# A change to a kernel

A Trainium2 kernel in raw Bass for eight cores. Each change is traced through the code before it is run; then its result is given, and at the end why.

## The inputs

From the reference program:

~~~python
kernel_name = 'mk_vit_tower_d1_tok_img768_r4_8f8e4e'
~~~

The reference program's inputs, by name, type and shape, before any split over the cores:

~~~text
x: float32 [64, 3, 224, 224]
L0_tok_W: float32 [192, 768]
L0_tok_b: float32 [192]
L0_attn_qkv_w: float32 [576, 192]
L0_attn_proj_w: float32 [192, 192]
L0_attn_proj_b: float32 [192]
L0_attn_rpe_w: float32 [16, 8]
L0_ffn_w_fc_sh: float32 [192, 192]
L0_ffn_w_proj_sh: float32 [192, 192]
L0_ffn_w1: float32 [8, 192, 192]
L0_ffn_w2: float32 [8, 192, 192]
L0_ffn_router_w: float32 [8, 192]
L0_ffn_balance_bias: float32 [8]
~~~

## The kernel

This version passes the check below. Parts that the changes do not touch are left out, as marked.

~~~python
import numpy as np
import concourse.bass as bass
from concourse import mybir
from concourse.alu_op_type import AluOpType as ALU
from contextlib import ExitStack
CORES = 8
IMAGES, CHANNELS, SIDE = 64, 3, 224
GRID = 14
PATCH = SIDE // GRID
TOKENS = GRID * GRID
C = 192
HEADS = 12
HD = C // HEADS
EXPERTS = 8
EPS = 1e-5
PAIRS = IMAGES // 2 // CORES
HALF = TOKENS // 2
TILES = 4
PT = 2 * TOKENS
KX = CHANNELS * PATCH * PATCH // 128
CLO = 128
CHI = C - CLO
CD = C + CHI
SLOT = 32
GROUPS = HEADS // 4
NEAR = 3
VD = C + HEADS * NEAR
HID = (EXPERTS + 1) * C
HT = (HID + 127) // 128
RT = EXPERTS * C // 128
SHARED = HT - RT
SHARED_ORDER = [*reversed(range(RT, HT))]
LAST_ROWS = HID - 128 * (HT - 1)
UNITS = 2 * HEADS // 2
OGROUPS = 2 * GROUPS
PROB_BUFS = 2
# ... lines 37 to 39 left out
ALL_UNITS = PAIRS * UNITS
HEADS_IN_ALL = 2 * ALL_UNITS
SCORES, PROBT, OUT = 3, 3, 4
# ... lines 43 to 66 stand in the diff
    at = np.stack(np.meshgrid(np.arange(GRID), np.arange(GRID), indexing="ij"), -1).reshape(-1, 2).astype(np.float64)
    far = np.round(np.sqrt(((at[:, None] - at[None]) ** 2).sum(-1)))
# ... lines 69 to 77 left out
def planned(table, S):
    return [(f, n) for f in reversed(range(PAIRS)) for n in table.get(S - UNITS * (f + 1), ())]
def qk_due(S):
    if S == 0:
        return [(0, GROUPS - 1)]
    return [((S - at) // UNITS + 1, g) for g, at in enumerate(QK_AT)
            if (S - at) % UNITS == 0 and 1 <= (S - at) // UNITS + 1 < PAIRS]
def tiles_due(S, part):
# ... lines 86 to 97 stand in the diff
def shared_by_parts(S, part):
    uses = [(("fc", f, i), True, True) for f, i in tiles_due(S, part)]
    uses += [(("y", f, group, b), not second, second) for f, group, b, second in chunks_due(S, part)]
    if (S, part) in PATCHES_AT:
# ... lines 102 to 104 left out
def ring_uses(S, part):
    p, s = divmod(S, UNITS)
    f, q = p - 1, p + 1
    keys = []
    if 0 <= f < PAIRS:
# ... lines 110 to 116 stand in the diff
            keys.append(("v", p, 1))
        if q < PAIRS and s == XT_AT:
# ... lines 119 to 123 left out
def bank_plan():
    bank_of, before, last = {}, {}, {}
# ... lines 126 to 141 left out
    for S in range(SLOTS):
# ... lines 143 to 149 left out
                if closes:
                    closed[bank_of[key]] = count
# ... lines 152 to 158 stand in the diff
    return next(group for group, tiles in enumerate(PASS_TILES) if SHARED + i in tiles)
def vit_kernel(nc, a, out):
# ... lines 161 to 166 left out
    with ctx:
        def sb(name, shape, dt=f32):
            return ctx.enter_context(nc.sbuf_tensor(name, shape, dt))
# ... lines 170 to 178 left out
        w_fc = sb("w_fc", [128, 2, 2, HT * 128], f32r)
        w_out = sb("w_out", [128, HT, C])
        b_rt = sb("b_rt", [HALF, TILES, EXPERTS])
        masks = sb("masks", [HALF, 2, NEAR, TOKENS], mybir.dt.uint8)
# ... lines 183 to 195 stand in the diff
        xt = sb("xt", [128, 3, PT], f32r)
        x2t = sb("x2t", [128, 3, PT], f32r)
# ... lines 198 to 204 left out
        inv_sum = sb("inv_sum", [HALF, TILES, HEADS])
# ... lines 206 to 216 left out
        late_gates = sb("late_gates", [128, RT - EARLY_GATES, PT])
        hid = sb("hid", [128, RT + SHARED, PT])
        high = sb("high", [128, PT], f32r)
# ... lines 220 to 233 stand in the diff
        q_high = k[:, 1]
        bank = [ctx.enter_context(nc.psum_tensor(f"bank{i}", [128, 512], f32)) for i in range(8)]
        def at(*use):
            return bank[BANK_OF[use]]
# ... lines 238 to 241 left out
        warm_in, constants_set = sem("warm_in"), sem("constants_set")
        weights_split, qk_w_split, qk_w_ready, bias_w_ready, bias_w_in = (
# ... lines 244 to 252 stand in the diff
        scores_ready, biased, max_ready, probs_ready = (
            sem("scores_ready"), sem("biased"), sem("max_ready"), sem("probs_ready"))
# ... lines 255 to 257 left out
        inv_ready, inv_wide_in, inv_spread, o_normed = sem("inv_ready"), sem("inv_wide_in"), sem("inv_spread"), sem("o_normed")
        proj_ready, h2_ready = sem("proj_ready"), sem("h2_ready")
        x2t_ready, x2t_high_in, x2t_in, logits_in, logits_ready, exp_ready = (
            sem("x2t_ready"), sem("x2t_high_in"), sem("x2t_in"), sem("logits_in"), sem("logits_ready"), sem("exp_ready"))
        routing = sem("routing")
        comb_ready, combt_ready, combt_in = sem("comb_ready"), sem("combt_ready"), sem("combt_in")
# ... lines 264 to 266 left out
        fc_ready, r_ready, squared, hid_by_pool, hid_by_vector = (
# ... lines 268 to 287 left out
        def emptied(engine, use):
# ... lines 289 to 319 left out
            elif by_vector(*n):
                engine.wait_ge(hid_by_vector, RT * n[0] + n[1] + 1 - relus(n[0], n[1] + 1))
            else:
                engine.wait_ge(r_ready, relus(n[0], n[1] + 1))
        def hidden_done(engine, n):
            f, i = divmod(n, RT)
            if by_vector(f, i):
                engine.wait_ge(hid_by_vector, n + 1 - relus(f, i + 1))
            else:
                engine.wait_ge(hid_by_pool, relus(f, i + 1))
        def hid_free(engine, f, group):
            if f:
                engine.wait_ge(y_ready, PASSES * (f - 1) + 2 * group + 2)
        def rows_of(j):
            return 128 if j < HT - 1 else LAST_ROWS
        block = ctx.enter_context(nc.Block())
        @block.sync
        def _(sp):
# ... lines 338 to 353 left out
            sp.wait_ge(bias_w_ready, 2)
            load(late_loads, late_w_in)
            for q in range(2, PAIRS):
                load_x(q)
            def load_gates(f):
                sp.wait_ge(combt_in, f + 1)
                if f:
                    sp.wait_ge(hid_by_pool, RT * f)
                def rows_from(e, rows):
                    return comb_t[e:128:EXPERTS, :].unsqueeze(1).to_broadcast([COPIES, rows // COPIES, PT])
                for n in range(EXPERTS // 2):
                    e, i = 2 * n, 3 * n
                    sp.dma_start(gates(i), rows_from(e, 128)).then_inc(gates_in[n], 16)
                    sp.dma_start(gates(i + 1)[0:64], rows_from(e, 64)).then_inc(gates_in[n], 16)
                    sp.dma_start(gates(i + 1)[64:128], rows_from(e + 1, 64)).then_inc(gates_in[n], 16)
                    sp.dma_start(gates(i + 2), rows_from(e + 1, 128)).then_inc(gates_in[n], 16)
# ... lines 370 to 378 left out
            sp.wait_ge(y_stored, 2 * 16 * PAIRS)
        @block.gpsimd
        def _(pool):
            pool.memset(minus_half[:], -0.5).then_inc(constants_set, 1)
# ... lines 383 to 391 stand in the diff
                tiles = h[:, q, 2 * b:2 * b + 2, :]
                pool.tensor_tensor(tiles, tiles, b_tok[:].to_broadcast([HALF, 2, C]), ALU.add).then_inc(h_ready, 1)
            def proj_bias(q):
                pool.wait_ge(xn_ready[0], q + 1)
                pool.wait_ge(late_w_in, 16 * len(late_loads))
                pool.tensor_tensor(h[:, q], h[:, q], b_proj[:].to_broadcast([HALF, TILES, C]), ALU.add).then_inc(h_pb_ready, 1)
            def v_low(q, b):
                pool.wait_ge(v_high_in, 2 * q + b + 1)
                for e in range(4):
                    at = v[:, 2 * b:2 * b + 2, e::4, :]
# ... lines 402 to 406 left out
            def fc_low(j):
                cols = slice(j * 128, (j + 1) * 128)
                pool.wait_ge(fc_high_ready, j + 1)
                pool.tensor_tensor(w_fc[:, 1, :, cols], fc_raw[:, :, cols], plain(w_fc[:, 0, :, cols]),
                                   ALU.subtract).then_inc(fc_low_ready, 1)
            def shared_square(f, n):
# ... lines 413 to 424 stand in the diff
            def low_probs(U, jt):
# ... lines 426 to 428 left out
                if jt == 1:
                    pool.tensor_tensor(probs_th[:, U % 2, jt, :], probs_t[:, jt, :],
                                       one[:].to_broadcast([HALF, PT]), ALU.mult).then_inc(probs_high_ready, 1)
# ... lines 432 to 438 stand in the diff
            v_low(0, 0)
# ... lines 440 to 458 stand in the diff
                    token_bias(*H_RAW_AT[S])
# ... lines 460 to 469 left out
        def _(act):
            def fc_high(j):
                cols = slice(j * 128, (j + 1) * 128)
                act.wait_ge(fc_w_in, 16)
                nc.scalar.copy(w_fc[:, 0, :, cols], fc_raw[:, :, cols]).then_inc(fc_high_ready, 1)
            def h_raw(q, b):
# ... lines 476 to 481 stand in the diff
                for c in range(2):
                    act.wait_ge(xt_ready, 2 * q + c + 1)
                    nc.scalar.copy(xt[:, 0, :] if c == 0 else high[:], at("xt", q, c)[:, 0:PT]).then_inc(xt_high_in, 1)
            def x2t_out(f):
                act.wait_ge(xt_in, 2 * min(f + 2, PAIRS))
                for c in range(2):
                    act.wait_ge(x2t_ready, 2 * f + c + 1)
                    nc.scalar.copy(x2t[:, 0, :] if c == 0 else high[:], at("x2t", f, c)[:, 0:PT]).then_inc(x2t_high_in, 1)
            def qk_high(q, g):
# ... lines 491 to 493 left out
                nc.scalar.activation(k[:, 0, g, :], at("qk", q, g, 1)[:, 0:PT], ACT.Identity,
                                     bias=k_far[:, 0:1]).then_inc(qk_high_in, 1)
# ... lines 496 to 507 left out
            def exponentials(U, e):
# ... lines 509 to 513 left out
                for half in range(2):
                    last = nc.scalar.activation(
                        probs[:, U % PROB_BUFS, e, half, :], scores[0:HALF, half * TOKENS:(half + 1) * TOKENS], ACT.Exp,
                        bias=neg_max[:, U % PROB_BUFS, e, half:half + 1],
                        accum_out=prob_sum[:, pair % 2, 2 * img + half, 2 * hp + e:2 * hp + e + 1])
                last.then_inc(probs_ready, 1)
            def inv_widened(f):
# ... lines 521 to 527 stand in the diff
                    if U >= 2:
                        act.wait_ge(pv_done, U - 1)
                    nc.scalar.copy(probs_th[:, U % 2, jt, :], bank[PROBT][0:HALF, 0:PT])
                if U >= 1:
                    act.wait_ge(probs_low_ready, 2 * (U - 1) + jt + 1)
                nc.scalar.copy(probs_t[:, jt, :], bank[PROBT][0:HALF, 0:PT]).then_inc(probst_in, 1)
            def o_out(U):
                pair, img, hp = unit(U)
                act.wait_ge(pv_done, U + 1)
                if pair:
                    act.wait_ge(proj_ready, 2 * pair)
                nc.scalar.copy(o[:, hp // 2, img * TOKENS:(img + 1) * TOKENS], bank[OUT][:, 0:TOKENS]).then_inc(o_in, 1)
            def shared_out(f):
                hid_free(act, f, 0)
                for n in range(SHARED):
                    rows = rows_of(SHARED_ORDER[n])
                    act.wait_ge(shared_ready, SHARED * f + n + 1)
                    if n == 0:
                        if f:
                            act.wait_ge(hid_by_pool, RT * f)
                        nc.scalar.copy(logits_t, at("shared", f, n)[LAST_ROWS:LAST_ROWS + EXPERTS, 0:PT]).then_inc(logits_in, 1)
                    nc.scalar.activation(hid[0:rows, RT + n, :], at("shared", f, n)[0:rows, 0:PT],
                                         ACT.Relu).then_inc(shared_relu, 1)
            def tile_out(f, i):
                if by_vector(f, i):
                    return
# ... lines 554 to 561 stand in the diff
            v_out(0, 0)
            for S in range(SLOTS):
                p, s = divmod(S, UNITS)
                f, q = p - 1, p + 1
# ... lines 566 to 581 stand in the diff
                    probst_out(S - 1, 1)
                if S in H_RAW_AT:
                    h_raw(*H_RAW_AT[S])
                if chain and s == X2T_AT:
# ... lines 586 to 595 stand in the diff
                        for gates_sem in gates_in:
                            act.wait_ge(gates_sem, 4 * 16 * f)
                    nc.scalar.copy(comb_t[:], at("combt", f)[:, 0:PT]).then_inc(combt_in, 1)
# ... lines 599 to 611 left out
        def _(dve):
# ... lines 613 to 627 left out
            def value_weights():
                for c in range(2):
                    dve.wait_ge(bias_w_ready, c + 1)
                    nc.vector.tensor_copy(w_vd_in[:, c, C:VD], at("bw", c)[:, 0:HEADS * NEAR]).then_inc(bias_w_in, 1)
# ... lines 632 to 634 left out
                nc.vector.tensor_tensor(w_vd[:, 1], w_vd_in, plain(w_vd[:, 0]), ALU.subtract).then_inc(bias_w_in, 1)
            def statistics(which, src, b):
# ... lines 637 to 666 stand in the diff
                return nc.vector.scalar_tensor_tensor(out=out_ap, in0=plain(high), scalar=low_rows[0:rows, which:which + 1],
                                                      in1=value, op0=ALU.mult, op1=ALU.add)
            def h_from(b):
                dve.wait_ge(tok_ready, 2 * b + 2)
                nc.vector.tensor_tensor(
                    h[:, 0, 2 * b:2 * b + 2, :], at("tok", 0, b)[0:HALF, 0:2 * C].rearrange("q (t c) -> q t c", t=2),
                    b_tok[:].to_broadcast([HALF, 2, C]), ALU.add).then_inc(first_h_ready, 1)
# ... lines 674 to 704 left out
            def row_max(U, e):
# ... lines 706 to 708 left out
                nc.vector.tensor_reduce(neg_max[:, U % PROB_BUFS, e, :],
                                        at("scores", 2 * U + e)[0:HALF, 0:PT].rearrange("q (i t) -> q i t", i=2), AX.X, ALU.max,
                                        negate=True).then_inc(max_ready, 1)
            def o_norm(f, g):
# ... lines 713 to 725 stand in the diff
                dve.wait_ge(x2t_high_in, 2 * f + 2)
                stack(x2t[:, 2, :], high[:], at("x2t", f, 1)[:, 0:PT], LOW_CHI).then_inc(x2t_in, 1)
# ... lines 728 to 761 left out
            def gated_square(f, i):
                value, tile = at("fc", f, i)[:, 0:PT], hid[:, i, :]
                dve.wait_ge(fc_ready, RT * f + i + 1)
                dve.wait_ge(gates_in[i // 3], 4 * 16 * (f + 1))
                hid_free(dve, f, group_of(i))
                nc.vector.scalar_tensor_tensor(out=tile, in0=value, scalar=0.0, in1=gates(i),
                                               op0=ALU.max, op1=ALU.mult).then_inc(gated_ready, 1)
                dve.wait_ge(gated_ready, RT * f + i + 1 - relus(f, i + 1))
                nc.vector.tensor_tensor(tile, value, tile, ALU.mult).then_inc(hid_by_vector, 1)
            def pass_added(f, group, b):
                rows = h[:, f, 2 * b:2 * b + 2, :]
                dve.wait_ge(y_ready, PASSES * f + 2 * group + b + 1)
                if group:
                    dve.wait_ge(y_in, PASSES * f + 2 * group + b - 1)
                last = group == len(PASS_TILES) - 1
                if last and f:
                    dve.wait_ge(y_stored, 2 * 16 * f)
                nc.vector.tensor_tensor(y[:, 2 * b:2 * b + 2, :] if last else rows,
                                        at("y", f, group, b)[0:HALF, 0:2 * C].rearrange("q (t c) -> q t c", t=2),
                                        rows, ALU.add).then_inc(y_in, 1)
            def last_y_out():
                f = PAIRS - 1
                dve.wait_ge(y_stored, 2 * 16 * f)
                for b in range(2):
                    dve.wait_ge(y_ready, PASSES * f + b + 1)
                    nc.vector.tensor_tensor(y[:, 2 * b:2 * b + 2, :],
                                            at("last y", b)[0:HALF, 0:2 * C].rearrange("q (t c) -> q t c", t=2),
                                            h[:, f, 2 * b:2 * b + 2, :], ALU.add).then_inc(y_in, 1)
# ... lines 790 to 793 left out
            statistics(0, h[:, 0], 0)
# ... lines 795 to 804 stand in the diff
            qk_low(0, 0)
            qk_weights(2)
            dve.wait_ge(masks_ready, 2)
            for S in range(SLOTS):
                p, s = divmod(S, UNITS)
                f, q = p - 1, p + 1
                chain = 0 <= f < PAIRS
# ... lines 812 to 814 left out
                if chain and s == INV_AT:
                    dve.wait_ge(probs_ready, 2 * UNITS * (f + 1))
                    nc.vector.reciprocal(inv_sum[:], prob_sum[:, f % 2]).then_inc(inv_ready, 1)
# ... lines 818 to 821 left out
                if chain and s == INV_AT + 1:
# ... lines 823 to 843 stand in the diff
                if chain and s == INV_LAST_AT + 1:
                    o_norm(f, 2)
                if q < PAIRS and s == LN1_AT:
# ... lines 847 to 855 stand in the diff
            last_y_out()
        @block.tensor
        def _(pe):
            def taken(*use):
                if BEFORE[use]:
                    emptied(pe, BEFORE[use])
                return at(*use)
            def bias_weights():
                pe.wait_ge(weights_split, 2)
                for c in range(2):
                    to = taken("bw", c)
# ... lines 867 to 884 left out
            def patch_products(q, t):
                pe.wait_ge(x_in[t], 16 * q + 16)
                to = taken("tok", q, t // 2) if t % 2 == 0 else at("tok", q, t // 2)
# ... lines 888 to 894 left out
            def qk_products(q, g):
                if g == 0:
                    pe.wait_ge(xt_in, 2 * q + 2)
                if q == 0:
                    pe.wait_ge(qk_w_ready, g + 1)
                for i in range(2):
                    cols = slice((i * GROUPS + g) * 128, (i * GROUPS + g + 1) * 128)
                    channels(taken("qk", q, g, i)[:, 0:PT], lambda part, c: w_qk[:, part, c, cols],
                             lambda n: xt[:, n, :], False).then_inc(qk_ready, 1)
            def v_products(q, b):
                to = taken("v", q, b)
                for t in (2 * b, 2 * b + 1):
                    last = channels(to[0:HALF, (t % 2) * VD:(t % 2 + 1) * VD], lambda part, c: w_vd[:, part, c],
                                    lambda n: xt[:, n, t * HALF:(t + 1) * HALF], True)
                last.then_inc(v_ready, 1)
            def scores(U, e):
                pair, img, hp = unit(U)
                to = taken("scores", 2 * U + e)
# ... lines 913 to 917 left out
                for half in range(2):
                    part = to[0:HALF, half * TOKENS:(half + 1) * TOKENS]
                    rows = slice(img * TOKENS + half * HALF, img * TOKENS + (half + 1) * HALF)
# ... lines 921 to 934 left out
            def values(U):
                pair, img, hp = unit(U)
                pe.wait_ge(probs_low_ready, 2 * U + 2)
                if hp == 0:
                    pe.wait_ge(v_in, 2 * pair + img + 1)
                to = taken("out", U // 2) if hp % 2 == 0 else at("out", U // 2)
                terms = [(e, jt, part) for e in range(2) for jt in range(2) for part in (probs_th, probs_tl)]
                for i, (e, jt, part) in enumerate(terms):
                    last = nc.tensor.matmul(to[:, 0:TOKENS], v[:, 2 * img + jt, 2 * hp + e, :],
                                            part[:, U % 2, jt, e * TOKENS:(e + 1) * TOKENS],
                                            start=hp % 2 == 0 and i == 0, stop=hp % 2 == 1 and i == len(terms) - 1)
                last.then_inc(pv_done, 1)
            def inverse_spread(f, g):
                pe.wait_ge(inv_wide_in, f + 1)
# ... lines 949 to 955 stand in the diff
                to = taken("proj", f, b)
# ... lines 957 to 971 left out
            def logits_transposed(f):
                pe.wait_ge(logits_in, f + 1)
                to = taken("logits", f)
                for t in range(TILES):
                    last = nc.tensor.matmul(to[0:HALF, t * EXPERTS:(t + 1) * EXPERTS],
                                            logits_t[:, t * HALF:(t + 1) * HALF],
                                            ident[LAST_ROWS:LAST_ROWS + EXPERTS, LAST_ROWS:LAST_ROWS + EXPERTS],
                                            start=True, stop=True)
                last.then_inc(logits_ready, 1)
# ... lines 981 to 989 left out
            def second_operands(f, n):
                shared = n < SHARED
                j = SHARED_ORDER[n] if shared else n - SHARED
                rows = rows_of(j)
                if shared:
                    pe.wait_ge(shared_hid, SHARED * f + n + 1)
                else:
                    hidden_done(pe, RT * f + j)
                return hid[0:rows, RT + n if shared else j, :], w_out[0:rows, j, :]
            def second_chunk(f, group, b, second):
                to = at("y", f, group, b) if second else taken("y", f, group, b)
                t = 2 * b + second
                for i, n in enumerate(PASS_TILES[group]):
                    tile, weights = second_operands(f, n)
                    last = nc.tensor.matmul(to[0:HALF, second * C:(second + 1) * C], tile[:, t * HALF:(t + 1) * HALF], weights,
# ... lines 1005 to 1023 stand in the diff
                f, q = p - 1, p + 1
                if 0 <= f < PAIRS:
                    if s == INV_AT:
# ... lines 1027 to 1032 left out
                    if s == X2T_AT:
                        pe.wait_ge(xn_ready[1], f + 1)
# ... lines 1035 to 1042 stand in the diff
                    v_products(p, 1)
                if q < PAIRS and s == XT_AT:
# ... lines 1045 to 1065 left out
            for S in range(SLOTS):
                if S + 1 < ALL_UNITS:
                    scores(S + 1, 0)
                if 0 <= S - 1 < ALL_UNITS:
# ... lines 1070 to 1075 stand in the diff
                    second_chunk(*chunk)
                if (S, 0) in PATCHES_AT:
                    patch_products(*PATCHES_AT[S, 0])
                if S + 1 < ALL_UNITS:
# ... lines 1080 to 1087 stand in the diff
                for chunk in chunks_due(S, 1):
# ... lines 1089 to 1096 stand in the diff
        return np.ascontiguousarray(np.stack([w[:CLO], np.concatenate([w[CLO:], w[CLO:]])], 1))
    r = {}
# ... lines 1099 to 1115 left out
    proj = np.zeros((GROUPS, 4, SLOT, C), f)
# ... lines 1117 to 1150 left out
~~~

## The check

Each version is built for the chip and then run in the instruction-level simulator with its race detector on. The run must end, and the outputs must be finite and agree with the reference within bounds. A version can fail by a data race, a semaphore race, a deadlock, NaN or inf, wrong values, a read of memory that it has not written, or a refusal by the build. The simulator fills memory that was never written with NaN and refuses most reads of bytes that still belong to an earlier tile.

## Change 1, to the kernel above

~~~diff
--- before.py
+++ after.py
@@ -43,24 +43,26 @@
 RING, WIDE_RING, WIDE_FROM = (5, 6, 7), (5, 6, 7, 2, 3, 4), ALL_UNITS + 3
 Y_LAST = (0, 1)
 VALUE_LAG = 2
-INV_AT, INV_LAST_AT, PROJ_AT, X2T_AT, HIDDEN_AT, LOGITS_AT, COMB_AT = 0, 1, 3, 5, 6, 7, 8
-TILES_AT = {(9, 0): (0,), (10, 0): (1, 2), (11, 0): (3, 4), (12, 0): (5,), (12, 1): (6,), (13, 0): (7,), (13, 1): (8,),
-            (14, 0): (9,), (15, 0): (10,), (16, 0): (11,)}
-GATING_LAG, SECOND_LAG = 2, 2
-VECTOR_TILES = (0, 2, 4, 6, 8, 9, 11)
+INV_AT, INV_LAST_AT, PROJ_AT, X2T_AT, HIDDEN_AT, LOGITS_AT, COMB_AT = 0, 1, 3, 4, 5, 6, 7
+TILES_AT = {(6, 0): (0,), (6, 1): (1,), (7, 0): (2, 3), (7, 1): (4,), (8, 0): (5,), (9, 0): (6, 7), (10, 0): (8,), (11, 0): (9,),
+            (12, 0): (10,), (12, 1): (11,)}
+SQUARED_AT = {7: (0, 1), 8: (2, 3, 4), 9: (5,), 10: (6, 7), 11: (8,), 12: (9,), 13: (10, 11)}
+GATED_AT = {9: (0, 1), 10: (2, 3), 11: (4, 5), 12: (6, 7), 13: (8,), 14: (9, 10), 15: (11,)}
+VECTOR_TILES = ((), (), (10, 11), (1, 3, 5, 7, 9, 10, 11))
 PASS_TILES = ((0, 1, 2, 3, 4), (5, 6, 7, 8), (9, 10, 11, 12, 13))
-CHUNKS_AT = {(14, 1): ((0, 0, 0),), (16, 0): ((0, 0, 1),), (16, 1): ((0, 1, 0),), (17, 0): ((0, 1, 1),),
-             (17, 1): ((1, 0, 0),), (18, 0): ((1, 0, 1),), (19, 0): ((1, 1, 0), (1, 1, 1)),
-             (19, 1): ((2, 0, 0),), (20, 0): ((2, 0, 1),), (20, 1): ((2, 1, 0),), (21, 0): ((2, 1, 1),)}
-ADDED_AT = {16: (0, 0), 17: (0, 1), 18: (1, 0), 19: (1, 1), 20: (2, 0), 21: (2, 1)}
+CHUNKS_AT = {(11, 0): ((0, 0, 0),), (12, 0): ((0, 0, 1),), (13, 0): ((0, 1, 0),), (13, 1): ((0, 1, 1),),
+             (14, 0): ((1, 0, 0), (1, 0, 1)), (14, 1): ((1, 1, 0),), (15, 0): ((1, 1, 1),),
+             (16, 0): ((2, 0, 0), (2, 0, 1)), (16, 1): ((2, 1, 0),), (17, 0): ((2, 1, 1),)}
+ADDED_FIRST_AT = {14: (0, 1)}
+ADDED_AT = {12: (0, 0), 14: (1, 0), 15: (1, 1), 16: (2, 0), 17: (2, 1)}
 PASSES = 2 * len(PASS_TILES)
-LAST_SECOND_AT = {11: (0, 1, 2), 12: (3, 4), 13: (5, 6), 14: (7, 8), 15: (9, 10), 16: (11, 12), 17: (13,)}
-SLOTS = PAIRS * UNITS + max(LAST_SECOND_AT) + 1
-LN1_AT, XN_AT, XT_AT, PROJ_BIAS_AT = 3, 6, 6, 5
+LAST_SECOND_AT = {8: (0, 1), 11: (2, 3), 12: (4, 5, 6), 13: (7, 8, 9), 14: (10, 11, 12, 13)}
+SLOTS = PAIRS * UNITS + 18
+LN1_AT, XN_AT, XT_AT, PROJ_BIAS_AT = 5, 6, 6, 6
 QK_AT, V_AT = (9, 10, 11), (8, 2)
-PATCHES_AT = {(0, 0): (1, 0), (1, 0): (1, 1), (1, 1): (1, 2), (2, 0): (1, 3), (3, 0): (2, 0), (3, 1): (2, 1), (4, 0): (2, 2),
-              (4, 1): (2, 3), (5, 1): (3, 0), (6, 0): (3, 1), (7, 0): (3, 2), (7, 1): (3, 3)}
-H_RAW_AT = {1: (1, 0), 2: (1, 1), 3: (2, 0), 4: (2, 1), 6: (3, 0), 7: (3, 1)}
+PATCHES_AT = {(0, 0): (1, 0), (1, 0): (1, 1), (2, 0): (1, 2), (3, 0): (1, 3), (4, 0): (2, 0), (5, 0): (2, 1), (6, 0): (2, 2),
+              (7, 0): (2, 3), (12, 0): (3, 0), (13, 0): (3, 1), (14, 0): (3, 2), (16, 0): (3, 3)}
+H_RAW_AT = {1: (1, 0), 3: (1, 1), 5: (2, 0), 7: (2, 1), 13: (3, 0), 16: (3, 1)}
 LOW_CHI, LOW_HD = range(2)
 def buckets():
     alpha, beta, gamma = 1.9, 3.8, 15.2
@@ -86,12 +88,14 @@
     return [(f, i) for f in reversed(range(PAIRS)) for i in TILES_AT.get((S - UNITS * (f + 1), part), ())]
 def all_tiles_due(S):
     return tiles_due(S, 0) + tiles_due(S, 1)
-def gating_due(S):
-    return [(f, i) for f, i in all_tiles_due(S - GATING_LAG) if f < PAIRS - 1] + [(f, i) for f, i in all_tiles_due(S) if f == PAIRS - 1]
+def squared_due(S):
+    return planned(SQUARED_AT, S)
+def gated_due(S):
+    return planned(GATED_AT, S)
 def chunks_due(S, part):
     return [(f, *chunk) for f in range(PAIRS - 1) for chunk in CHUNKS_AT.get((S - UNITS * (f + 1), part), ())]
-def added_due(S):
-    due = [(f, *ADDED_AT[S - UNITS * (f + 1)]) for f in range(PAIRS - 1) if S - UNITS * (f + 1) in ADDED_AT]
+def added_due(table, S):
+    due = [(f, *table[S - UNITS * (f + 1)]) for f in range(PAIRS - 1) if S - UNITS * (f + 1) in table]
     return due[0] if due else None
 def last_seconds_due(S):
     return [n for f, n in planned(LAST_SECOND_AT, S) if f == PAIRS - 1]
@@ -110,7 +114,7 @@
         chain = {(INV_AT, 1): [("inv", f, 0), ("inv", f, 1)], (INV_LAST_AT, 1): [("inv", f, 2)],
                  (PROJ_AT, 0): [("proj", f, 0)], (PROJ_AT, 1): [("proj", f, 1)],
                  (X2T_AT, 1): [("x2t", f, 0), ("x2t", f, 1)], (HIDDEN_AT, 1): [("shared", f, n) for n in range(SHARED)],
-                 (LOGITS_AT, 1): [("logits", f)], (COMB_AT, 1): [("combt", f)]}
+                 (LOGITS_AT, 0): [("logits", f)], (COMB_AT, 1): [("combt", f)]}
         keys += chain.get((s, part), [])
     if part:
         if p < PAIRS and s == V_AT[1]:
@@ -152,7 +156,7 @@
     return bank_of, before
 BANK_OF, BEFORE = bank_plan()
 def by_vector(f, i):
-    return f == PAIRS - 1 and i in VECTOR_TILES
+    return i in VECTOR_TILES[f]
 def relus(f, i):
     return sum(not by_vector(g, n) for g in range(f + 1) for n in range(i if g == f else RT))
 def group_of(i):
@@ -183,13 +187,15 @@
         ident = sb("ident", [128, 128])
         low_rows = sb("low_rows", [128, 2])
         expert_no = sb("expert_no", [HALF, TILES, EXPERTS])
-        minus_half = sb("minus_half", [HALF, TILES])
         one = sb("one", [HALF, 1])
         x = sb("x", [128, TILES, KX, HALF])
         h = sb("h", [HALF, PAIRS, TILES, C])
         stats = sb("stats", [HALF, 2, TILES, 6])
         moments = sb("moments", [HALF, 2, TILES, 2])
         var_eps = sb("var_eps", [HALF, 2, TILES])
+        minus_mean = sb("minus_mean", [HALF, 2, TILES])
+        neg_mean = sb("neg_mean", [HALF, 2, TILES])
+        minus_half = sb("minus_half", [HALF, TILES])
         rstd = sb("rstd", [HALF, 2, TILES])
         act_warm = sb("act_warm", [HALF, 1])
         xn = sb("xn", [HALF, TILES, CD])
@@ -220,14 +226,17 @@
         spacer = sb("spacer", [HALF, 1])
         probs = probs_rows[0:HALF]
         y = x[:].rearrange("q t k c -> q (t k c)")[0:HALF, 0:TILES * C].rearrange("q (t c) -> q t c", t=TILES)
-        inv_wide = x[:].rearrange("q t k c -> q (t k c)")[0:HALF, TILES * C:TILES * C + TILES * HEADS * SLOT].rearrange(
-            "q (t n d) -> q t n d", t=TILES, n=HEADS)
+        early_inv, late_inv = [ap.rearrange("q (t n d) -> q t n d", t=TILES, n=HEADS) for ap in (
+            hid[0:HALF].rearrange("q j t -> q (j t)")[:, 0:TILES * HEADS * SLOT],
+            x[:].rearrange("q t k c -> q (t k c)")[0:HALF, TILES * C:TILES * C + TILES * HEADS * SLOT])]
         early_gates = w_tok[:].rearrange("q k c -> q (k c)")[:, 0:EARLY_GATES * PT].rearrange("q (j t) -> q j t", j=EARLY_GATES)
         comb = xn[:].rearrange("q t c -> q (t c)")[:, 0:TILES * 128].rearrange("q (t a e) -> q t a e", t=TILES, e=EXPERTS)
         routes = b_tok[:].rearrange("q a c -> q (a c)")[:, 0:5 * TILES * EXPERTS].rearrange("q (a t e) -> q a t e", a=5, t=TILES)
         sig, hot = routes[:, 0:3], routes[:, 3:5]
         no_rows = v[0:1, 0].rearrange("q n c -> q (n c)")[:, SLOT:SLOT + 128]
         diff = v_raw[:, :, C:VD]
+        def inv_wide(f):
+            return late_inv if f else early_inv
         def gates(i):
             return early_gates[:, i] if i < EARLY_GATES else late_gates[:, i - EARLY_GATES]
         logits_t = late_gates[LAST_ROWS:LAST_ROWS + EXPERTS, 0, :]
@@ -244,9 +253,9 @@
             sem("weights_split"), sem("qk_w_split"), sem("qk_w_ready"), sem("bias_w_ready"), sem("bias_w_in"))
         tok_ready, first_h_ready, h_raw_in, h_ready, h_pb_ready = (
             sem("tok_ready"), sem("first_h_ready"), sem("h_raw_in"), sem("h_ready"), sem("h_pb_ready"))
-        stats_ready, moments_ready, var_ready, rstd_ready, xn_written, xn_ready = (
+        stats_ready, moments_ready, factors_in, rstd_ready, norm_ready, xn_written, xn_ready = (
             [sem(name + which) for which in ("_1", "_2")]
-            for name in ("stats_ready", "moments_ready", "var_ready", "rstd_ready", "xn_written", "xn_ready"))
+            for name in ("stats_ready", "moments_ready", "factors_in", "rstd_ready", "norm_ready", "xn_written", "xn_ready"))
         xt_ready, xt_high_in, xt_in = sem("xt_ready"), sem("xt_high_in"), sem("xt_in")
         qk_ready, qk_high_in, qk_in = sem("qk_ready"), sem("qk_high_in"), sem("qk_in")
         v_ready, v_raw_in, v_high_in, v_in = sem("v_ready"), sem("v_raw_in"), sem("v_high_in"), sem("v_in")
@@ -383,9 +392,11 @@
             pool.memset(one[:], 1.0).then_inc(constants_set, 1)
             pool.memset(v[:].bitcast(f32), 0.0).then_inc(constants_set, 1)
             pool.wait_ge(constants_set, 3)
-            def inverse_std(which, n):
-                pool.wait_ge(var_ready[which], n + 1)
+            def norm_factors(which, n):
+                pool.wait_ge(factors_in[which], 2 * n + 2)
                 pool.tensor_tensor(rstd[:, which], var_eps[:, which], minus_half[:], ALU.pow).then_inc(rstd_ready[which], 1)
+                pool.wait_ge(rstd_ready[which], n + 1)
+                pool.tensor_tensor(neg_mean[:, which], minus_mean[:, which], rstd[:, which], ALU.mult).then_inc(norm_ready[which], 1)
             def token_bias(q, b):
                 pool.wait_ge(h_raw_in, 2 * (q - 1) + b + 1)
                 pool.wait_ge(norm_w_in, 16 * len(norm_loads))
@@ -413,12 +424,16 @@
                 tile = hid[0:rows_of(SHARED_ORDER[n]), RT + n, :]
                 pool.wait_ge(shared_relu, SHARED * f + n + 1)
                 pool.tensor_tensor(tile, tile, tile, ALU.mult).then_inc(shared_hid, 1)
-            def gated_square(f, i):
+            def tile_squared(f, i):
                 if by_vector(f, i):
                     return
                 tile = hid[:, i, :]
                 pool.wait_ge(r_ready, relus(f, i + 1))
                 pool.tensor_tensor(tile, tile, tile, ALU.mult).then_inc(squared, 1)
+            def tile_gated(f, i):
+                if by_vector(f, i):
+                    return
+                tile = hid[:, i, :]
                 pool.wait_ge(gates_in[i // 3], 4 * 16 * (f + 1))
                 pool.wait_ge(squared, relus(f, i + 1))
                 pool.tensor_tensor(tile, tile, gates(i), ALU.mult).then_inc(hid_by_pool, 1)
@@ -432,7 +447,7 @@
                     pool.wait_ge(probs_high_ready, U + 1)
                 pool.tensor_tensor(probs_tl[:, U % 2, jt, :], probs_t[:, jt, :],
                                    plain(probs_th[:, U % 2, jt, :]), ALU.subtract).then_inc(probs_low_ready, 1)
-            inverse_std(0, 0)
+            norm_factors(0, 0)
             pool.wait_ge(masks_raw_in, 16 * len(mask_loads))
             for half in range(2):
                 pool.tensor_copy(masks[:, half].rearrange("q m t -> q (m t)"), masks_raw[half]).then_inc(masks_ready, 1)
@@ -440,19 +455,18 @@
             for S in range(SLOTS):
                 p, s = divmod(S, UNITS)
                 f, q = p - 1, p + 1
-                now = gating_due(S)
                 if 0 <= S - 1 < ALL_UNITS:
                     low_probs(S - 1, 0)
-                if q < PAIRS and s == LN1_AT + 1:
-                    inverse_std(0, q)
-                if 0 <= f < PAIRS and s == PROJ_AT + 1:
-                    inverse_std(1, f)
-                for tile in now[:1]:
-                    gated_square(*tile)
+                if 0 <= f < PAIRS and s == X2T_AT:
+                    norm_factors(1, f)
+                for tile in gated_due(S):
+                    tile_gated(*tile)
                 if 0 <= S - 1 < ALL_UNITS:
                     low_probs(S - 1, 1)
-                for tile in now[1:]:
-                    gated_square(*tile)
+                if q < PAIRS and s == LN1_AT:
+                    norm_factors(0, q)
+                for tile in squared_due(S):
+                    tile_squared(*tile)
                 if S < HT:
                     fc_low(S)
                 if S in H_RAW_AT:
@@ -476,6 +490,22 @@
                 act.wait_ge(tok_ready, TILES * q + 2 * b + 2)
                 nc.scalar.copy(h[:, q, 2 * b:2 * b + 2, :],
                                at("tok", q, b)[0:HALF, 0:2 * C].rearrange("q (t c) -> q t c", t=2)).then_inc(h_raw_in, 1)
+            def normalised(which, n, src):
+                act.wait_ge(norm_ready[which], n + 1)
+                if which:
+                    act.wait_ge(xt_ready, 2 * min(n + 2, PAIRS))
+                    if n:
+                        act.wait_ge(combt_ready, n)
+                elif n:
+                    act.wait_ge(xt_ready, 2 * n)
+                    if n > 1:
+                        act.wait_ge(x2t_ready, 2 * (n - 1))
+                for t in range(TILES):
+                    last = nc.scalar.activation(xn[:, t, 0:C], src[:, t, :], ACT.Identity, bias=neg_mean[:, which, t:t + 1],
+                                                scale=rstd[:, which, t:t + 1])
+                last.then_inc(xn_written[which], 1)
+                act.wait_ge(xn_written[which], n + 1)
+                nc.scalar.copy(xn[:, :, C:CD], xn[:, :, CLO:C]).then_inc(xn_ready[which], 1)
             def xt_out(q):
                 if q > 1:
                     act.wait_ge(x2t_in, 2 * (q - 1))
@@ -521,7 +551,7 @@
                 act.wait_ge(inv_ready, f + 1)
                 if f:
                     act.wait_ge(inv_spread, GROUPS * f)
-                nc.scalar.copy(inv_wide[:], inv_sum[:].unsqueeze(3).to_broadcast([HALF, TILES, HEADS, SLOT])).then_inc(inv_wide_in, 1)
+                nc.scalar.copy(inv_wide(f), inv_sum[:].unsqueeze(3).to_broadcast([HALF, TILES, HEADS, SLOT])).then_inc(inv_wide_in, 1)
             def probst_out(U, jt):
                 act.wait_ge(probst_ready, 2 * U + jt + 1)
                 if jt == 0:
@@ -554,8 +584,9 @@
                 act.wait_ge(fc_ready, RT * f + i + 1)
                 hid_free(act, f, group_of(i))
                 nc.scalar.activation(hid[:, i, :], at("fc", f, i)[:, 0:PT], ACT.Relu).then_inc(r_ready, 1)
-            act.wait_ge(constants_set, 1)
-            nc.scalar.activation(act_warm[:], minus_half[:, 0:1], ACT.Exp)
+            act.wait_ge(constants_set, 2)
+            nc.scalar.activation(act_warm[:], one[:], ACT.Exp)
+            normalised(0, 0, h[:, 0])
             xt_out(0)
             act.wait_ge(attn_w_in, 16 * len(attn_loads))
             qk_high(0, 0)
@@ -566,16 +597,24 @@
                 chain = 0 <= f < PAIRS
                 if S < ALL_UNITS:
                     exponentials(S, 0)
+                if 0 <= S - 1 < ALL_UNITS:
+                    probst_out(S - 1, 0)
                 if chain and s == INV_AT:
                     inv_widened(f)
-                if 0 <= S - 1 < ALL_UNITS:
-                    probst_out(S - 1, 0)
                 if S == 0:
                     qk_high(0, 1)
                 if 0 <= S - VALUE_LAG - 1 < ALL_UNITS and (S - VALUE_LAG - 1) % 2 == 1:
                     o_out(S - VALUE_LAG - 1)
+                if chain and s == LOGITS_AT:
+                    act.wait_ge(logits_ready, f + 1)
+                    nc.scalar.activation(sig[:, 0].rearrange("q t e -> q (t e)"),
+                                         at("logits", f)[0:HALF, 0:TILES * EXPERTS], ACT.Exp, scale=-1.0).then_inc(exp_ready, 1)
                 for tile in tiles_due(S, 0):
                     tile_out(*tile)
+                if chain and s == X2T_AT:
+                    normalised(1, f, h[:, f])
+                if q < PAIRS and s == XN_AT:
+                    normalised(0, q, h[:, q])
                 if S < ALL_UNITS:
                     exponentials(S, 1)
                 if 0 <= S - 1 < ALL_UNITS:
@@ -586,10 +625,6 @@
                     x2t_out(f)
                 if chain and s == HIDDEN_AT:
                     shared_out(f)
-                if chain and s == LOGITS_AT:
-                    act.wait_ge(logits_ready, f + 1)
-                    nc.scalar.activation(sig[:, 0].rearrange("q t e -> q (t e)"),
-                                         at("logits", f)[0:HALF, 0:TILES * EXPERTS], ACT.Exp, scale=-1.0).then_inc(exp_ready, 1)
                 if chain and s == COMB_AT:
                     act.wait_ge(combt_ready, f + 1)
                     if f:
@@ -637,30 +672,16 @@
                 for t in (2 * b, 2 * b + 1):
                     last = nc.vector.bn_stats(stats[:, which, t, :], src[:, t, :])
                 last.then_inc(stats_ready[which], 1)
-            def normalise_begin(which, n):
+            def moments_of(which, n):
                 dve.wait_ge(stats_ready[which], 2 * n + 2)
                 nc.vector.memset(spacer[:], 0.0)
                 for t in range(TILES):
                     last = nc.vector.bn_aggr(moments[:, which, t, :], stats[:, which, t, :])
                 last.then_inc(moments_ready[which], 1)
                 dve.wait_ge(moments_ready[which], n + 1)
-                nc.vector.tensor_scalar(var_eps[:, which], moments[:, which, :, 1], EPS, None, ALU.add).then_inc(var_ready[which], 1)
-            def normalise_end(which, n, src):
-                dve.wait_ge(rstd_ready[which], n + 1)
-                if which:
-                    dve.wait_ge(xt_ready, 2 * min(n + 2, PAIRS))
-                    if n:
-                        dve.wait_ge(combt_ready, n)
-                elif n:
-                    dve.wait_ge(xt_ready, 2 * n)
-                    if n > 1:
-                        dve.wait_ge(x2t_ready, 2 * (n - 1))
-                for t in range(TILES):
-                    last = nc.vector.tensor_scalar(xn[:, t, 0:C], src[:, t, :], moments[:, which, t, 0:1], rstd[:, which, t:t + 1],
-                                                   ALU.subtract, ALU.mult)
-                last.then_inc(xn_written[which], 1)
-                dve.wait_ge(xn_written[which], n + 1)
-                nc.vector.tensor_copy(xn[:, :, C:CD], xn[:, :, CLO:C]).then_inc(xn_ready[which], 1)
+                nc.vector.tensor_scalar(var_eps[:, which], moments[:, which, :, 1], EPS, None, ALU.add).then_inc(factors_in[which], 1)
+                nc.vector.tensor_scalar(minus_mean[:, which], moments[:, which, :, 0], -1.0, None,
+                                        ALU.mult).then_inc(factors_in[which], 1)
             def low_part(out_ap, value, high):
                 return nc.vector.tensor_tensor(out_ap, value, plain(high), ALU.subtract)
             def stack(out_ap, high, value, which, rows=128):
@@ -713,13 +734,14 @@
                 dve.wait_ge(inv_spread, GROUPS * f + g + 1)
                 dve.wait_ge(o_in, OGROUPS * f + GROUPS + g + 1)
                 nc.vector.tensor_tensor(o[:, g, :], at("inv", f, g)[:, 0:PT], o[:, g, :], ALU.mult).then_inc(o_normed, 1)
-            def h2_from(f):
-                for b in range(2):
-                    dve.wait_ge(proj_ready, 2 * f + b + 1)
-                    dve.wait_ge(h_pb_ready, f + 1)
-                    rows = h[:, f, 2 * b:2 * b + 2, :]
-                    nc.vector.tensor_tensor(rows, at("proj", f, b)[0:HALF, 0:2 * C].rearrange("q (t c) -> q t c", t=2),
-                                            rows, ALU.add).then_inc(h2_ready, 1)
+            def h2_from(f, b):
+                dve.wait_ge(proj_ready, 2 * f + b + 1)
+                dve.wait_ge(h_pb_ready, f + 1)
+                rows = h[:, f, 2 * b:2 * b + 2, :]
+                nc.vector.tensor_tensor(rows, at("proj", f, b)[0:HALF, 0:2 * C].rearrange("q (t c) -> q t c", t=2),
+                                        rows, ALU.add).then_inc(h2_ready, 1)
+                dve.wait_ge(h2_ready, 2 * f + b + 1)
+                statistics(1, h[:, f], b)
             def x2t_stacks(f):
                 dve.wait_ge(x2t_high_in, 2 * f + 1)
                 low_part(x2t[:, 1, :], at("x2t", f, 0)[:, 0:PT], x2t[:, 0, :]).then_inc(x2t_in, 1)
@@ -795,10 +817,9 @@
             h_from(1)
             dve.wait_ge(first_h_ready, 2)
             statistics(0, h[:, 0], 1)
-            normalise_begin(0, 0)
+            moments_of(0, 0)
             qk_weights(0)
             bias_weights()
-            normalise_end(0, 0, h[:, 0])
             value_weights()
             xt_stacks(0)
             qk_weights(1)
@@ -823,21 +844,16 @@
                     o_norm(f, 0)
                     o_norm(f, 1)
                 if chain and s == PROJ_AT + 1:
-                    h2_from(f)
-                    dve.wait_ge(h2_ready, 2 * f + 2)
-                    statistics(1, h[:, f], 0)
-                    statistics(1, h[:, f], 1)
-                    normalise_begin(1, f)
-                if chain and s == X2T_AT:
-                    normalise_end(1, f, h[:, f])
+                    h2_from(f, 1)
+                    moments_of(1, f)
                 if chain and s == X2T_AT + 1:
                     x2t_stacks(f)
-                if q < PAIRS and s == XN_AT:
-                    normalise_end(0, q, h[:, q])
-                if q < PAIRS and s == XT_AT + 1:
+                if q < PAIRS and s == XT_AT + 2:
                     xt_stacks(q)
                 if chain and s == LOGITS_AT + 1:
                     route(f)
+                if added_due(ADDED_FIRST_AT, S):
+                    pass_added(*added_due(ADDED_FIRST_AT, S))
                 if S < ALL_UNITS:
                     bias(S, 1)
                     row_max(S, 1)
@@ -847,9 +863,11 @@
                     dve.wait_ge(h_ready, 2 * q)
                     statistics(0, h[:, q], 0)
                     statistics(0, h[:, q], 1)
-                    normalise_begin(0, q)
-                if added_due(S):
-                    pass_added(*added_due(S))
+                    moments_of(0, q)
+                if chain and s == PROJ_AT:
+                    h2_from(f, 0)
+                if added_due(ADDED_AT, S):
+                    pass_added(*added_due(ADDED_AT, S))
                 for tile in all_tiles_due(S):
                     if by_vector(*tile):
                         gated_square(*tile)
@@ -949,7 +967,7 @@
                 to = taken("inv", f, g)
                 for t in range(TILES):
                     last = nc.tensor.transpose(to[:, t * HALF:(t + 1) * HALF],
-                                               inv_wide[:, t, 4 * g:4 * g + 4, :].rearrange("q e d -> q (e d)"), ident[0:HALF, 0:HALF])
+                                               inv_wide(f)[:, t, 4 * g:4 * g + 4, :].rearrange("q e d -> q (e d)"), ident[0:HALF, 0:HALF])
                 last.then_inc(inv_spread, 1)
             def projection(f, b):
                 pe.wait_ge(o_normed, GROUPS * (f + 1))
@@ -1005,19 +1023,19 @@
                                             start=i == 0, stop=i == len(PASS_TILES[group]) - 1)
                 if second:
                     last.then_inc(y_ready, 1)
-            def last_second_product(n):
-                tile, weights = second_operands(PAIRS - 1, n)
+            def last_second_products(tiles):
+                operands = [(n, *second_operands(PAIRS - 1, n)) for n in tiles]
                 for b in range(2):
-                    if n == 0:
-                        to = taken("last y", b)
+                    to = taken("last y", b) if 0 in tiles else at("last y", b)
+                    if 0 in tiles:
                         for part in range(4):
                             nc.tensor.matmul(to[0:HALF, part * C // 2:(part + 1) * C // 2], no_rows[:, 0:HALF], no_rows[:, 0:C // 2],
                                              start=part == 0, stop=False)
-                    for t in (2 * b, 2 * b + 1):
-                        last = nc.tensor.matmul(at("last y", b)[0:HALF, (t % 2) * C:(t % 2 + 1) * C],
-                                                tile[:, t * HALF:(t + 1) * HALF], weights,
-                                                start=False, stop=n == HT - 1 and t % 2 == 1)
-                    if n == HT - 1:
+                    for n, tile, weights in operands:
+                        for t in (2 * b, 2 * b + 1):
+                            last = nc.tensor.matmul(to[0:HALF, (t % 2) * C:(t % 2 + 1) * C], tile[:, t * HALF:(t + 1) * HALF],
+                                                    weights, start=False, stop=n == HT - 1 and t % 2 == 1)
+                    if HT - 1 in tiles:
                         last.then_inc(y_ready, 1)
             def short_products(S):
                 p, s = divmod(S, UNITS)
@@ -1035,8 +1053,6 @@
                         transposes("x2t", f, x2t_ready)
                     if s == HIDDEN_AT:
                         shared_products(f)
-                    if s == LOGITS_AT:
-                        logits_transposed(f)
                     if s == COMB_AT:
                         gates_transposed(f)
                 if p < PAIRS and s == V_AT[1]:
@@ -1070,6 +1086,8 @@
                     probs_transposed(S - 1, 0)
                 if 0 <= S // UNITS - 1 < PAIRS and S % UNITS == PROJ_AT:
                     projection(S // UNITS - 1, 0)
+                if 0 <= S // UNITS - 1 < PAIRS and S % UNITS == LOGITS_AT:
+                    logits_transposed(S // UNITS - 1)
                 for tile in tiles_due(S, 0):
                     tile_products(*tile)
                 for chunk in chunks_due(S, 0):
@@ -1080,8 +1098,6 @@
                     scores(S + 1, 1)
                 if 0 <= S - 1 < ALL_UNITS:
                     probs_transposed(S - 1, 1)
-                if 0 <= S - VALUE_LAG < ALL_UNITS:
-                    values(S - VALUE_LAG)
                 short_products(S)
                 for tile in tiles_due(S, 1):
                     tile_products(*tile)
@@ -1089,8 +1105,10 @@
                     second_chunk(*chunk)
                 if (S, 1) in PATCHES_AT:
                     patch_products(*PATCHES_AT[S, 1])
-                for n in last_seconds_due(S):
-                    last_second_product(n)
+                if 0 <= S - VALUE_LAG < ALL_UNITS:
+                    values(S - VALUE_LAG)
+                if last_seconds_due(S):
+                    last_second_products(last_seconds_due(S))
 def lay_out(i):
     f = np.float32
     def two(w):
~~~

### Trace

1. Hunks in order, no judgement.
 - Schedule constants: the chain stages move earlier; `SQUARED_AT`, `GATED_AT` and `ADDED_FIRST_AT` are new; `VECTOR_TILES` becomes a tuple per pair, `((), (), (10, 11), (1, 3, 5, 7, 9, 10, 11))`; patches and `H_RAW_AT` move as late as slot 16; SLOTS = 48 + 18 = 66.
 - `gating_due` is split into `squared_due` and `gated_due`; `added_due` takes a table.
 - `ring_uses`: logits move to part 0.
 - `by_vector`: `i in VECTOR_TILES[f]` for every f.
 - Buffers: `minus_mean` and `neg_mean` are new; `inv_wide(0)` is the front of `hid`, later ones lie in `x`.
 - Semaphores: `factors_in` replaces `var_ready`; `norm_ready` is new.
 - Pool: `norm_factors`; `gated_square` is split into `tile_squared` and `tile_gated`.
 - Scalar: `normalised` writes `xn`; act_warm reads `one`; `inv_widened` and the logits Exp move.
 - Vector: `moments_of`, `h2_from(f, b)` with statistics; `normalise_end` is removed; `xt_stacks` moves to `XT_AT + 2`.
 - Tensor: `inv_wide(f)`, `last_second_products`, logits in part 0, `values` later in the slot.

2. Geometry: PAIRS = 64/2/8 = 4, UNITS = 12, HID = 9·192 = 1728, HT = 14, RT = 12, SHARED = 2, PT = 392. The new tensors add 3 small columns' worth of bytes, so no space sum is needed.

3. Normalisation arithmetic. Vector writes `var_eps` and `minus_mean` = -mean, two increments of `factors_in[which]`. Pool waits for `2 * n + 2` (2, 4, 6, 8), writes rstd, waits for `rstd_ready`, and writes neg_mean = -mean·rstd. Scalar computes x·rstd - mean·rstd through scale and bias, and the Trainium skill's ScalarE page allows [P,1] operands for both. The value is right, and each new name is written before it is read.

4. Is `minus_mean` overwritten while Pool still reads it? For which = 0, n = 1 the Vector write is in slot 5; n = 0's `xt_stacks(0)` came before the loop and waits for a copy that follows xn, which follows `norm_ready`. For n = 2 the write is in slot 17, after `xt_stacks(1)` in slot 8. For which = 1, `x2t_stacks` plays that part. Ordered.

5. Can the first `normalised(1, 0)` block a cycle? Slot 16: Scalar does `probst_out(15, 0)` first, then waits for `norm_ready[1]`. Pool in slot 16 does `low_probs(15, 0)` (fed by that copy), then waits for `factors_in[1]` from Vector's `moments_of(1, 0)` in slot 16. That waits for proj_ready, given by the projection in slot 15. `xt_ready` 4 was reached in slot 6. No cycle here.

6. `early_inv` uses 4·12·32 = 1536 floats, so hid tiles 0 to 3 (4·392 = 1568), rows 0:98. It is written in slot 12 and read by the transposes of slots 12 and 13. `tile_out(0, 0)` is in slot 18 and waits for `fc_ready`, issued on Tensor after those reads; the TensorE page says matmuls complete in program order. Against `tile_out(0, 0)` the `hid` side closes. Whether a startup load is staged in hid is decided by lines left out.

7. Late patches and aliases. `early_gates` lies in `w_tok`, whose last patch read is slot 16; gates of f = 0 load only after `combt_in`, slot 19, fed by a later Tensor transpose. `routes` lies in `b_tok`: Pool's last `token_bias(3, 1)` is in slot 16, and the Exp in slot 18 follows Scalar's wait for `probs_low_ready` >= 33, incremented by Pool in slot 17. Both hold.

8. `comb` shares `xn`. `xt_stacks(q)` used to run at 7 before `route` at 8; now `route` is at 7 and `xt_stacks` at 8. In slot 19 does Vector know that the slot-18 transposes of xn finished? The waits of `route` before its write to comb are left out, so this stays open. The same holds for the call of `v_products(q, 0)` in slot 8 and its wait on `xt_in`.

9. Now the changed `by_vector` and the counts. `tile_gated` begins `if by_vector(f, i): return` and otherwise increments `hid_by_pool` by 1. Tiles by Pool: f = 0: 12; f = 1: 12; f = 2: 12 - 2 = 10; f = 3: 12 - 7 = 5. Cumulative: 12, 24, 34, 39. `hidden_done` uses `relus(f, i + 1)`, for example relus(2, 12) = 34, and for vector tile (2, 10) it wants hid_by_vector >= 35 - 34 = 1. These two follow the change.

10. Who still counts in `RT * f`? `shared_out(f)` has
 `if f: act.wait_ge(hid_by_pool, RT * f)`
 before it copies `logits_t`. f = 1 wants 12, f = 2 wants 24: both are reached. f = 3 wants 36, while the first three pairs give only 34. In the old version all vector tiles belonged to f = 3, so 36 was right. No hunk touches this line. `load_gates(f)` has the same `sp.wait_ge(hid_by_pool, RT * f)`, also 36 for f = 3.

11. Could two f = 3 tiles on Pool lift the count from 34 to 36? Pool's f = 3 tiles are 0, 2, 4, 6, 8. `tile_gated(3, 0)` first waits for `gates_in[0]` >= 4·16·4 = 256. Those last increments come from `load_gates(3)`, which waits for `combt_in` >= 4 and hid_by_pool >= 36. `combt_in` 4 needs combt of f = 3, hence the routing, `exp_ready`, `logits_transposed(3)`, `logits_in` >= 4, and that is the increment of the copy behind Scalar's wait in `shared_out(3)`. So Scalar stops in slot 53 (48 + HIDDEN_AT 5) at hid_by_pool 34 < 36, and everything that could raise it sits behind it.

12. Does Vector's work raise this semaphore? `gated_square` ends in `.then_inc(hid_by_vector, 1)`, not hid_by_pool. `tile_squared` increments `squared`, and `shared_square` increments `shared_hid`. Nothing printed supplies the missing 2, and an extra increment would break the `relus` waits of `hidden_done`.

13. Remaining places. In `last_second_products`, the 0-containing list (0, 1) comes first and opens both banks; 13 is in the last list, so `y_ready` comes once per b. `act.wait_ge(constants_set, 2)` covers `one`, the second memset. No fault that would come first is shown.

14. Weighing: the comb/xn order and the v wait are open possibilities in lines left out. The wait for 36 against a reachable 34 is certain on every schedule and forms a closed cycle through logits, routing, gate load and Pool gating. The forecast is a deadlock in the last pair's hidden stage.

Verdict before the run: it deadlocks (chance of passing: 3 in 100).

### Result

The version failed with a data race.

~~~text
RaceCondition: Single-core race (core 0)
READ(xt) without proper synchronization with prior op WRITE(xt) which is DVE instruction #169, but this READ is only synchronized with DVE instructions through #168.
Prior Instruction I-2406 : DVE TensorScalarPtr wait:S[xt_high_in]>=4 out=[dt.float32r@xt_set+784:[[1176, 128], [1, 392]]] in=[dt.float32@high_set:[[392, 128], [1, 392]], dt.float32@low_rows_set:[[2, 128], [1, 1]], dt.float32@bank7_set:[[512, 128], [1, 392]]] op0=AluOpType.mult reverse0=False op1=AluOpType.add reverse1=False apply_transpose=False is_tensor_scalar_addr=False is_scalar_tensor_tensor=True is_tensor_tensor_scan=False negate_second_output=False  update:S[xt_in]++1
Current Instruction I-4444 :  PE Matmult out=[dt.float32@bank5_set:[[512, 98], [1, 228]]] in=[dt.float32r@w_vd_set+228:[[912, 128], [1, 228]], dt.float32r@xt_set+784:[[1176, 128], [1, 98]]] start_tensor_calc=False stop_tensor_calc=False tile_size=(128, 128) tile_position=(0, 0) 
~~~

## Why change 1 failed

Another version passed the same check. Against the failing version (the hunks that bear on the fault; 5 others are left out):

~~~diff
--- before.py
+++ after.py
@@ -920,6 +924,7 @@
                     channels(taken("qk", q, g, i)[:, 0:PT], lambda part, c: w_qk[:, part, c, cols],
                              lambda n: xt[:, n, :], False).then_inc(qk_ready, 1)
             def v_products(q, b):
+                pe.wait_ge(xt_in, 2 * q + 2)
                 to = taken("v", q, b)
                 for t in (2 * b, 2 * b + 1):
                     last = channels(to[0:HALF, (t % 2) * VD:(t % 2 + 1) * VD], lambda part, c: w_vd[:, part, c],
~~~

`v_products(q, b)` opens with `to = taken("v", q, b)` and its printed body has no wait on `xt_in`, although it reads `xt[:, n, ...]`. The message matches pair 1. The Vector write waits for `xt_high_in` >= 4 and fills `xt` at +784 = 2·392, plane 2. The matmul reads columns 0 to 97 of that plane against `w_vd` +228: `v_products(1, 0)`, t = 0. V_AT[0] = 8 puts it in slot 8; that call site is left out, so the slot is likely.

Before the change, `xt_stacks(1)` ran in slot 7, ahead of `row_max(7, 1)`. `exponentials(7, 1)` needs that maximum, and slot 8's `probs_transposed(7, 1)` precedes `short_products`. So the order was inherited, provided that `probs_transposed` waits for those exponentials, as its data require; its body is left out. With `s == XT_AT + 2` the stacks run in slot 8, and slot 7's chain no longer covers them. `qk_products` waits for `xt_in`, but only in slot 9. Which wait carries Tensor to #168 is not printed.

The added `pe.wait_ge(xt_in, 2 * q + 2)` asks for 4, both increments of pair 1, and cures the fault. The deciding rule is the Trainium skill's overview: engines run in parallel and only semaphores order them. A chip can therefore read stale rows of pair 0; not run.

The trace in hindsight. Step 8 went wrong. It noticed that `xt_stacks` had moved to slot 8 and then left "`v_products(q, 0)` in slot 8 and its wait on `xt_in`" open as a matter of left-out lines. The body of `v_products` is printed: `taken("v", q, b)`, the `channels` loop, `v_ready`. The only printed Tensor wait on `xt_in` is in `qk_products`, and `QK_AT = (9, 10, 11)` places that a slot later. Asking what the moved write had preceded in slot 7 would have shown the lost path through `row_max(7, 1)`. Step 13's "No fault that would come first is shown" is false for the same reason. Step 2 also miscounts, without effect on the result: `minus_mean` and `neg_mean` are the only new tensors (`minus_half` only moves), and each adds 2·4 floats, so 64 bytes per partition together.

Steps 9 to 12 recount correctly: 12 + 12 + 10 = 34 against `RT * f` = 36, with the counts that could follow sitting behind that wait. That deadlock is a real second fault by the printed code, but it lies in slot 53, long after slot 8. It was not reached in the run, and the passing version does not have it.

To carry over. When a write moves one slot later, list every reader on other engines and check that each one waits on the write's own semaphore, since a reader without such a wait may have been ordered only through later work of the writer's old slot.
